# A change to a kernel

A Trainium2 kernel in raw Bass. Each change is traced through the code before it is run; then its result is given, and at the end why.

## The inputs

The reference program's inputs, by name, type and shape:

~~~text
L0_attn_x: float32 [16, 256, 256]
L0_attn_wq_codes: float32 [256, 2048]
L0_attn_wq_scales: float32 [8, 2048]
L0_attn_bq: float32 [2048]
L0_attn_wk_codes: float32 [256, 2048]
L0_attn_wk_scales: float32 [8, 2048]
L0_attn_bk: float32 [2048]
L0_attn_wv_codes: float32 [256, 2048]
L0_attn_wv_scales: float32 [8, 2048]
L0_attn_bv: float32 [2048]
L0_attn_wo_codes: float32 [2048, 256]
L0_attn_wo_scales: float32 [64, 256]
L0_attn_bo: float32 [256]
L0_ffn_gate_weight: float32 [64, 256]
L0_ffn_Wg: float32 [64, 176, 256]
L0_ffn_Wu: float32 [64, 176, 256]
L0_ffn_Wd: float32 [64, 256, 176]
L0_ffn_Sg: float32 [352, 256]
L0_ffn_Su: float32 [352, 256]
L0_ffn_Sd: float32 [256, 352]
~~~

## The kernel

This version passes the check below. Parts that the changes do not touch are left out, as marked.

~~~python
from contextlib import ExitStack
import concourse.bass as bass
from concourse import mybir
F32 = mybir.dt.float32
F16 = mybir.dt.float16
U32 = mybir.dt.uint32
I32 = mybir.dt.int32
ALU = mybir.AluOpType
ACT = mybir.ActivationFunctionType
AX = mybir.AxisListType.X
NP = 8
NH = 16
# ... lines 13 to 27 left out
GROUPS = (6, 7, 0, 1, 2, 3, 4, 5)
BATCH = ((0, 1), (2, 3), (4, 5, 6), (7, 8, 9), (10, 11, 12), (13, 14, 15))
# ... lines 30 to 34 left out
POOL_LAST = ("s0 s1 s2 s3 s4 s5 s6 s7 x0 x1 s9 x2 s11 x3 s13 x4 s15 x5 x6 x7 "
             "x8 x10 x12 x14").split()
SUMMED = [int(n[1:]) for n in POOL_LAST if n[0] == "s"]
S95, SO95 = 1024.0, 64.0
SL = S95 * SO95
DVE_LAST = "b0 b1 b2 b3 b4 v9 b5 v11 v13 v15".split()
EPS = 1e-5
RSQRT_MAGIC = float(0x5F3759DF)
# ... lines 43 to 49 left out
NB = 6
# ... lines 51 to 124 left out
def tail_work(who, chain, work):
    for name in TAIL_ORDER[who].split():
# ... lines 127 to 146 left out
class Chain:
# ... lines 148 to 150 left out
    def step(self, engine, slot, fn, waits=(), alone=False):
        before = self.n
        self.n += 1
        if self.tail is not None and slot in (self.tail, self.tail + 101):
            slot = self.tail + self.tails
            self.tails += 1
        def run(eng):
            if not alone:
                eng.wait_ge(self.sem, before)
            for s, v in waits:
                eng.wait_ge(s, v)
            fn(eng).then_inc(self.sem, 1)
        self.plan[engine].setdefault(slot, []).append(run)
        return self.n
    def place(self, engine, fn):
        self.plan[engine].setdefault(self.tail + self.tails, []).append(fn)
        self.tails += 1
def build(nc, x, wc, wsc, wo_c, wo_s, bqkv, bo, gateT, sguT, sdT, ewT, ewd, out):
    ctx = ExitStack()
    with ctx:
# ... lines 171 to 174 left out
        bank = [ctx.enter_context(nc.psum_tensor(f"bank{i}", [128, 512], F32)) for i in range(8)]
        bS, bV, bO, bACC, bP0, bP1 = bank[0:2], bank[2], bank[3], bank[4:6], bank[6], bank[7]
# ... lines 177 to 231 left out
        fMV = Af[:, 192:256].rearrange("p (t n) -> p t n", t=32)
        fNW = Af[:, 256:384].rearrange("p (k t) -> p k t", k=4)
# ... lines 234 to 236 left out
        grec = sb("grec", [128, 4])
# ... lines 238 to 267 left out
        sgh = take(1408, F16).rearrange("p (l m c n) -> p l m c n", l=2, m=2, c=2)
        sdh = take(768, F16).rearrange("p (l j n) -> p l j n", l=2, j=3)
        sl = take(1024).rearrange("p (b n) -> p b n", b=2)
        af = take(1024).rearrange("p (b n) -> p b n", b=2)
        ah = take(3072, F16).rearrange("p (b l j n) -> p b l j n", b=2, l=2, j=3)
        yst = take(2048).rearrange("p (b t n) -> p b t n", b=2, t=4)
        shared_end = at[0]
        BE = take(NB * ROW).rearrange("p (b n) -> p b n", b=NB)
        BT = take(2 * 192).rearrange("p (b n) -> p b n", b=2)
        sl2 = take(2 * 192).rearrange("p (b n) -> p b n", b=2)
        ac2 = take(2 * 192).rearrange("p (b j n) -> p b j n", b=2, j=2)
        OW = take(4 * 256).rearrange("p (b n) -> p b n", b=4)
        OUT95 = take(256)
        OUTH = take(256, F16).rearrange("p (l n) -> p l n", l=2)
        identS = take(128)
        LB = take(ROW)
        assert at[0] <= 16384
        assert 8192 <= shared_end
        fin = [a.rearrange("p (k t n) -> p k t n", k=2, t=4) for a in
               [RB[:, k * 2048:(k + 1) * 2048] for k in range(4)] +
               [HTf[:, 0:2048], HTf[:, 2048:4096], Wf[:, 4224:4224 + 2048], Wf[:, 4224 + 2048:4224 + 4096]]]
        x1 = [SCf[:, 0:1024].rearrange("p (t n) -> p t n", t=4), SSf[:, 0:1024].rearrange("p (t n) -> p t n", t=4),
              XN[:, :, :], P[:, :, :].rearrange("p a (b n) -> p (a b) n", n=D)] + [X[:, g, :, :] for g in range(4)]
        def flat(a, dims):
            return a.rearrange(dims).bitcast(F32)
        HW = [HTf[:, k * 1216:(k + 1) * 1216] for k in range(5)]
        WHOLE = {**{k: RB[:, k * 1216:(k + 1) * 1216] for k in range(6)}, 6: take(1216), 7: HW[0], 8: HW[1], 9: HW[2],
                 10: SCf[:, 0:1216], 15: RT[:, 0, :, :].rearrange("p t c -> p (t c)")[:, 0:1216], 16: HW[3], 17: HW[4]}
        EG = {b: a[:, 0:704] for b, a in WHOLE.items()}
        ED = {b: a[:, 704:1216] for b, a in WHOLE.items()}
        XNf, Pf = XN[:, :, :].rearrange("p t n -> p (t n)"), P[:, :, :].rearrange("p a n -> p (a n)")
        EG[11], ED[11] = SSf[:, 0:704], XNf[:, 0:512]
        EG[12], ED[12] = Pf[:, 0:704], XNf[:, 512:1024]
        EG[13], ED[13] = flat(PH[:, :, :, :], "p b l n -> p (b l n)")[:, 0:704], flat(O[:, :, :], "p l n -> p (l n)")
        EG[14], ED[14] = flat(PT[:, :, :, :, :, :], "p b l t c q -> p (b l t c q)")[:, 0:704], Af[:, 512:1024]
        assert len(EG) == NRING and at[0] <= 16384 and 5 * 1216 <= LATE * 1024
        W95T = Wf[:, 0:2048].bitcast(F16)
        YL = {g: HTf[:, g * 1024:(g + 1) * 1024].rearrange("p (t n) -> p t n", t=4) for g in range(LATE, NP)}
        wix = sb("wix", [96, NB, 1], U32)
# ... lines 307 to 313 stand in the diff
        s_pt = [sem(f"s_pt{i}") for i in range(NPT)]
        s_x1 = [sem(f"s_x1{i}") for i in range(2)]
        s_sc = [sem(f"s_sc{i}") for i in range(2)]
        s_ew = [sem(f"s_ew{i}") for i in range(NRING)]
        s_be = [sem(f"s_be{i}") for i in range(NB)]
        s_ya = [sem(f"s_ya{i}") for i in range(2)]
        s_o95 = [sem(f"s_o95{i}") for i in range(4)]
        s_ys = [sem(f"s_ys{i}") for i in range(2)]
        s_fl = [sem(f"s_fl{i}") for i in range(NP)]
        plan = {k: {} for k in ("pe", "act", "dve", "pool", "sp")}
        XC, PO, LC = Chain(s["xc"], plan), Chain(s["po"], plan), Chain(s["lc"], plan)
        PRO = -1
        END = NU + TAIL_AT + 3
        PO.tail = END
        def mean_var(which, at):
            return bACC[0][:, 8:16].rearrange("p (t n) -> p t n", n=2) if at is first else MV[which]
        def stats(ch, which, at, src, waits=()):
            v, y, a, b = (NW[which][:, k, :] for k in range(4))
            if at is first:
                v, b = bACC[0][:, 0:4], bACC[0][:, 4:8]
            mv = mean_var(which, at)
            def bn(t):
                return lambda eng: eng.bn_stats(ST[which][:, t, :], src(t))
            def bns(eng):
                for t in range(4):
                    r = bn(t)(eng)
                return r
            def ag(eng):
                for t in range(4):
                    r = eng.bn_aggr(mv[:, t, :], ST[which][:, t, :])
                return r
            if at is whole:
                yield ch.step("dve", at("dve"), bns, waits)
            else:
                for t in range(4):
                    yield ch.step("dve", at("dve"), bn(t), () if t else waits, alone=t > 0)
            yield ch.step("dve", at("dve"), ag)
            yield ch.step("dve", at("dve"), lambda e: e.tensor_scalar(v, mv[:, :, 1], EPS, None, ALU.add))
            yield ch.step("dve", at("dve"), lambda e: e.tensor_scalar(y.bitcast(I32), v.bitcast(I32), -0.5, RSQRT_MAGIC,
                                                                ALU.mult, ALU.add))
            for k in range(3):
# ... lines 355 to 358 left out
                yield ch.step("dve", at("dve"), lambda e: e.scalar_tensor_tensor(out=y, in0=b, scalar=1.5, in1=y,
                                                                           op0=ALU.add, op1=ALU.mult))
        def normal(ch, which, at, dst, src, waits=()):
# ... lines 362 to 365 left out
            def one(t):
                return lambda eng: eng.activation(dst(t), src(t), ACT.Identity, bias=NW[which][:, 3, t:t + 1],
# ... lines 368 to 372 left out
            if at is whole:
                n = ch.n
                def two(eng):
                    for t in range(2, 4):
                        r = eng.tensor_scalar(dst(t), src(t), NW[which][:, 1, t:t + 1], NW[which][:, 3, t:t + 1],
                                              ALU.mult, ALU.add)
# ... lines 379 to 433 left out
        def x_jobs(bp):
# ... lines 435 to 446 left out
            if bp:
                ready = halves(XC, at, lambda c: XN[:, :, c * 128:(c + 1) * 128], lambda l, c: XH[:, l, c, :, :],
                               [(s["tx"], 32 * (bp - 1))])
                def turned(eng, l):
                    eng.wait_ge(s["xc"], ready)
                    eng.wait_ge(s["k"], 16 * (bp - 1))
                    turn_rows(eng, XT[:, bp % 2, l, :, :], XH[:, l, :, :, :], s["tx"])
                for l in range(2):
                    plan["sp"].setdefault(begin + TURN_X[l], []).append(lambda e, l=l: turned(e, l))
                xt_ready[bp] = (s["tx"], 32 * bp)
# ... lines 457 to 466 left out
        def w_job(n):
# ... lines 468 to 499 left out
            def check(eng):
                eng.wait_ge(s["wl"], n + 1)
                if n:
                    eng.wait_ge(s["lf"], n)
                eng.activation(unused[:, :], lo, ACT.Abs, accum_out=lowsum[:, n:n + 1]).then_inc(s["lf"], 1)
# ... lines 505 to 510 left out
        def flag_jobs():
            def rows(eng):
                eng.wait_ge(s["lf"], 32)
# ... lines 514 to 520 left out
        def post_jobs(bp):
# ... lines 522 to 527 left out
            for h in range(2):
                acc_free[(bp, h)] = PO.step(
                    "dve", END - 1 if last and h == 0 else at("dve"),
                    lambda e, h=h: e.scalar_tensor_tensor(out=A[:, 2 * h:2 * h + 2, :],
# ... lines 532 to 534 left out
                                                          op0=ALU.mult, op1=ALU.add),
                    [(s["wo"], (bp + 1) * 32 - 1 + h), (s["cd"], 16 * 2), (s["th"], 32 * bp)])
# ... lines 537 to 542 left out
            for t in range(0, 4, n):
                PO.step(who, at(who), lambda e, t=t, n=n: e.tensor_tensor(
                    X[:, g, t:t + n, :], X[:, g, t:t + n, :], A[:, t:t + n, :], ALU.add), alone=not last and t > 0)
# ... lines 546 to 548 left out
            if bp >= 2:
                w = [(s_sc[rt], 16 * 24 * (bp // 2)), (s["hd"], 32 * (bp - 1))]
# ... lines 551 to 554 left out
            def store(eng, h, n=n):
                eng.wait_ge(s["po"], n)
                if bp and h == 0:
                    eng.wait_ge(s["hd"], 32 * bp)
                eng.dma_start(rows(Hd, h), RT[:, rt, 2 * h:2 * h + 2, 0:D]).then_inc(s["hd"], 16)
# ... lines 560 to 567 left out
            if last:
                banks = (bP1, bO)
                def last_turn(eng, c, n=n):
# ... lines 571 to 575 left out
                    r.then_inc(s["lt"], 1)
                def last_high(eng, c):
                    eng.wait_ge(s["lt"], c + 1)
                    eng.activation(HT[:, bp, 0, c, :], banks[c][:, :], ACT.Copy, scale=SX).then_inc(s["lh"], 1)
# ... lines 580 to 583 left out
                for c in range(2):
                    PO.step("dve", at("dve"), lambda e, c=c: e.scalar_tensor_tensor(
                        out=HT[:, bp, 1, c, :], in0=banks[c][:, :], scalar=SX, in1=HT[:, bp, 0, c, :],
                        op0=ALU.mult, op1=ALU.subtract), [(s["lh"], c + 1)], alone=c > 0)
                ht_ready[bp] = (s["po"], PO.n)
            else:
                ready = halves(PO, at, lambda c: RT[:, rt, :, c * 128:(c + 1) * 128], lambda l, c: AH[:, l, c, :, :])
                def turned(eng, l):
# ... lines 592 to 594 left out
                    turn_rows(eng, HT[:, bp, l, :, :], AH[:, l, :, :, :], s["th"])
                for l in range(2):
                    plan["sp"].setdefault(base + TURN_P[l], []).append(lambda e, l=l: turned(e, l))
                ht_ready[bp] = (s["th"], 32 * (bp + 1))
# ... lines 599 to 607 left out
            PO.step("pe", pe_at(0), logits, [k_read(pe_at(0)), (s["c0"], 4), ht_ready[bp]])
            lg = bP1[:, :].rearrange("p (t l e) -> p t e l", t=4, l=2)
            n = PO.step("dve", at("dve"), lambda e: e.tensor_reduce(Sx[:, :, :], lg, AX, ALU.add))
# ... lines 611 to 613 left out
            def gexp(eng):
                for t in range(4):
                    r = eng.activation(Sx[:, t, :], Sx[:, t, :], ACT.Exp, bias=gm1[:, t:t + 1],
# ... lines 617 to 646 left out
            PO.step("dve", at("dve"), lambda e: e.reciprocal(grec[:, :], gsum[:, :]))
            PO.step("dve", at("dve"), lambda e: e.tensor_tensor(
                weights, weights, grec[:, :].unsqueeze(2).broadcast_to([128, 4, E]), ALU.mult))
# ... lines 650 to 660 left out
            def place_rows(eng, n=picked):
                eng.wait_ge(s["po"], n)
                eng.wait_ge(*k_read(pe_at(1)))
                pos(eng).then_inc(s["lp"], 1)
# ... lines 665 to 668 left out
            PO.step("dve", at("dve"), lambda e: e.scalar_tensor_tensor(
                out=C1[:, :, :], in0=pp, scalar=-float(E), in1=K64[:, :].unsqueeze(1).broadcast_to([128, 4, E]),
                op0=ALU.mult, op1=ALU.add), [(s["lp"], bp + 1)])
# ... lines 672 to 674 left out
            ranked = PO.step("dve", at("dve"), lambda e: e.tensor_scalar(
                ix[:, rt, :, :].rearrange("p t k -> p (t k)"), c8[:, :, :].rearrange("p t k -> p (t k)"),
                -1.0, 8192.0, ALU.mult, ALU.add), w)
# ... lines 678 to 681 left out
            for t in range(4):
                for k in range(6):
                    def scatter(eng, t=t, k=k, n=ranked):
                        if (bp, t * 6 + k) in REST:
                            eng.wait_ge(s["saf"], REST[bp, t * 6 + k])
                        eng.wait_ge(s["po"], n)
                        eng.wait_ge(s["bi"], 16 * NBZ)
# ... lines 689 to 696 left out
            if not last:
                PO.step("dve", at("dve"), lambda e: e.tensor_reduce(
                    Ms[:, :], M[:, :, :].rearrange("p t e -> p e t"), AX, ALU.add))
                PO.step("dve", at("dve"), lambda e: e.tensor_tensor(MC[:, :], MC[:, :], Ms[:, :], ALU.add))
            PO.step("dve", at("dve"), lambda e: e.scalar_tensor_tensor(
                out=Lt[:, :, :], in0=tid[:, 4 * bp:4 * bp + 4].unsqueeze(2).broadcast_to([128, 4, E]), scalar=1.0,
                in1=M[:, :, :], op0=ALU.add, op1=ALU.mult))
            PO.step("dve", at("dve"), lambda e: e.tensor_reduce(
                Ls[:, :], Lt[:, :, :].rearrange("p t e -> p e t"), AX, ALU.max))
            PO.step("dve", at("dve"), lambda e: e.tensor_tensor(L[:, :], L[:, :], Ls[:, :], ALU.max))
        x_jobs(0)
        for n in range(32):
            w_job(n)
        for who, kinds in PROLOGUE.items():
            parts = {"x": iter(plan[who][PRO][:-6]), "w": iter(plan[who][PRO][-6:])}
            plan[who][PRO] = [next(parts[kind]) for kind in kinds]
            assert not [f for part in parts.values() for f in part]
        LOW_READY = flag_jobs()
        for bp in range(NP):
            if bp + 1 < NP:
                x_jobs(bp + 1)
            post_jobs(bp)
        A_FREE = a_free[NP - 1]
        LAST = END + 101
        PO.step("pe", LAST, lambda e: e.transpose(bP1[0:E, 0:128], L[:, :], ident[:, :]))
        PO.step("dve", LAST, lambda e: e.tensor_reduce(lmax[:, :], bP1[0:E, 0:128], AX, ALU.max))
        PO_END = PO.step("dve", LAST, lambda e: e.tensor_scalar(lix[:, :], lmax[:, :], -1.0, 0.0, ALU.add, ALU.max))
        def last_tokens(eng):
            eng.wait_ge(s["po"], PO_END)
            eng.wait_ge(s["hd"], 32 * NP)
            eng.indirect_dma_start(LB[0:E, 0:D], None, Hd, bass.IndirectOffsetOnAxis(ap=lix[:, 0:1], axis=0),
                                   bounds_check=4095, oob_is_err=False).then_inc(s["lb"], 16)
        plan["pool"][END + 100].insert(LB_AT, last_tokens)
        def last_rows(eng):
            eng.wait_ge(s["lb"], 16)
            eng.wait_ge(s["po"], PO_END)
            eng.wait_ge(s["bi"], 16 * NBZ)
            eng.dma_start(BUF[(CAP - 1) * E:CAP * E, :], LB[0:E, :]).then_inc(s["dd"], 16)
        plan["sp"].setdefault(END + 101, []).append(last_rows)
# ... lines 736 to 741 stand in the diff
        def batch_of(i):
            return [i in b for b in BATCH].index(True)
        def place(i):
            return GROUPS[i // 2], i % 2
        def run_plan(who, eng, slot, k=0, n=1):
            fs = plan[who].get(slot, [])
            for f in fs[len(fs) * k // n:len(fs) * (k + 1) // n]:
                f(eng)
        SLOTS = range(0, END)
        def at_place(who, eng):
            return lambda u, j: [f(eng) for f in plan[who].get((u, j), [])]
        def chain_run(who, eng):
            done = [0]
            def run(n):
                for k in range(done[0], n):
                    run_plan(who, eng, END + k)
                done[0] = n
            return run
        GB = ((bV, bP0), (bS[0], bS[1]), (bV, bO))
        MT = (128, 128, 96)
        SHARED = [(sgh[:, 0, m, :, :], sgh[:, 1, m, :, :], sgf[:, m, :, :]) for m in range(2)] + [
            (sdh[:, 0, 0:2, :], sdh[:, 1, 0:2, :], sdf[:, 0:2, :]), (sdh[0:96, 0, 2, :], sdh[0:96, 1, 2, :], sdf[0:96, 2, :])]
        def up_bank(k):
            return GB[k % 2 if k < 3 * LATE else 2]
        block = ctx.enter_context(nc.Block())
        @block.sync
        def _(eng):
            eng.dma_start(bqk[:, :, :], bqkv).then_inc(s["cd"], 16)
            eng.dma_start(bo1[:, :], bo.rearrange("(a n) -> a n", a=1).broadcast_to([128, D])).then_inc(s["cd"], 16)
            eng.dma_start(gTf[:, :, :], gateT.rearrange("(c p) e -> p c e", p=128)).then_inc(s["gt"], 16)
            run_plan("sp", eng, PRO)
            def turn_p(w):
                eng.wait_ge(s["pld" if w % 2 == 0 else "plp"], w // 2 + 1)
                if w >= NPT:
                    eng.wait_ge(s["pv"], w - NPT + 1)
                eng.dma_start_transpose(PTB[w % NPT].rearrange("p l t c q -> p (l t c) q"),
                                        PHB[w % NPT].rearrange("p l n -> p (l n)")).then_inc(s_pt[w % NPT], 16)
            work = {"T": turn_p, "bg": lambda *a: run_plan("sp", eng, *a)}
            for slot in SLOTS:
                slot_work("sp", slot, work)
                if BUF_ZERO_AT <= slot < BUF_ZERO_AT + 2 * NBZ and slot % 2 == 0:
# ... lines 783 to 785 left out
                    eng.dma_start(BUF[n * 256:(n + 1) * 256, :].rearrange("(k p) c -> p k c", p=128),
                                  zrow[:, :].unsqueeze(1).broadcast_to([128, 2, ROW])).then_inc(s["bi"], 16)
                if slot in SHARED_AT:
                    m, c = divmod(SHARED_AT.index(slot), 2)
                    eng.wait_ge(s["tx"], 32 * (NP - 1))
                    eng.dma_start(sgf[:, m, c, :], sguT[m, c * 128:(c + 1) * 128, :]).then_inc(s["sw"], 16)
                if slot == 232:
                    eng.wait_ge(s["xc"], XC.n)
                    eng.dma_start(sdf[:, 0:2, :], sdT[0:256, :].rearrange("(j p) n -> p j n", p=128)
                                  ).then_inc(s["sw"], 16)
                    eng.dma_start(sdf[0:96, 2, :], sdT[256:352, :]).then_inc(s["sw"], 16)
                if Y_ZERO_AT <= slot < Y_ZERO_AT + 2 * NYZ and slot % 2 == 0:
# ... lines 798 to 800 left out
                    eng.dma_start(Y[k][r * 256:(r + 1) * 256, :].rearrange("(k p) c -> p k c", p=128),
                                  zrow[:, 0:D].unsqueeze(1).broadcast_to([128, 2, D])).then_inc(s["yi"], 16)
            eng.wait_ge(s["wo"], NU)
            def expert_weights(e):
                b = e % NRING
                if e >= NRING:
                    eng.wait_ge(s["eo"], e - NRING + 1)
                elif b in (7, 8, 9, 16, 17):
                    eng.wait_ge(s["sg"], 3 * (((b - 6 if b < 10 else b - 12) * 1216 - 1) // 1024 + 1))
                eng.dma_start(EG[b], ewT[e]).then_inc(s_ew[b], 16)
                eng.dma_start(ED[b][0:88, :], ewd[e]).then_inc(s_ew[b], 16)
            def expert_rows(e):
                b = e % NB
                if e >= NB:
                    eng.wait_ge(s["eow"], e - NB + 1)
                    eng.wait_ge(s["wix"], e - NB + 1)
# ... lines 817 to 820 left out
            for e in range(3, 7):
                eng.wait_ge(s["saf"], e - 1)
                expert_weights(e)
            eng.wait_ge(s["swl"], 4)
            eng.wait_ge(s["pld"], NI)
            eng.wait_ge(s["plp"], NI)
            eng.wait_ge(s["xc"], XC.n)
            for k in range(NPT):
                eng.wait_ge(s_pt[k], 16 * len(range(k, NU, NPT)))
            eng.wait_ge(s["pv"], NU)
            eng.wait_ge(s["po"], A_FREE)
            for e in range(10, 15):
                eng.wait_ge(s["saf"], e - 5)
                expert_weights(e)
            for e in range(7, 10):
                expert_weights(e)
            eng.wait_ge(s_sc[0], 16 * 24 * 4)
            expert_weights(15)
            expert_weights(16)
            run_plan("sp", eng, END + 101)
            eng.wait_ge(s["dd"], 16)
            for k in range(2):
                eng.wait_ge(s_sc[k], 16 * 24 * 4)
            for e in range(NB):
                expert_rows(e)
            expert_weights(NRING - 1)
            for k in range(2):
                eng.wait_ge(s_x1[k], 32 * 2)
            for e in range(E):
                if e + NRING < E:
                    expert_weights(e + NRING)
                if e + NB < E:
                    expert_rows(e + NB)
                eng.wait_ge(s["eow"], e + 1)
                eng.dma_start(OUT95[e:e + 1, :], OW[CAP - 1:CAP, e % 4, :]).then_inc(s_o95[e % 4], 16)
                if 55 <= e < 59:
                    g = e - 55
                    eng.wait_ge(s["eo"], 54)
                    eng.dma_start(x1[g], Xd[g * 512:(g + 1) * 512, :].rearrange("(t p) d -> p t d", p=128)
                                  ).then_inc(s["xr"], 16)
            def load_sum(g, k):
# ... lines 862 to 873 stand in the diff
                eng.wait_ge(s["fx"], sum(1 for i in PLAIN if i < 2 * n + 2))
                if any(i < 2 * n + 2 for i in MIXED):
                    eng.wait_ge(s["fy"], sum(1 for i in MIXED if i < 2 * n + 2))
                eng.dma_start(out[g * 512:(g + 1) * 512, :].rearrange("(t p) d -> p t d", p=128), fin[g][:, 0, :, :]
                              ).then_inc(s["fo"], 16)
            eng.wait_ge(s["fo"], 16 * NP)
        @block.gpsimd
        def _(eng):
            cg = [0]
            def c(ins, wait=False):
                ins.then_inc(s["cg"], 1)
                cg[0] += 1
                if wait:
                    eng.wait_ge(s["cg"], cg[0])
            c(eng.memset(ident[:, :], 0.0), True)
            c(eng.affine_select(out=ident[:, :], in_=ident[:, :], compare_op=ALU.not_equal, fill=1.0, base=0,
                                pattern=[[-1, 128]], channel_multiplier=1))
            run_plan("pool", eng, PRO)
            c(eng.memset(tri[:, :], 1.0), True)
            c(eng.affine_select(out=tri[:, :], in_=tri[:, :], compare_op=ALU.is_gt, fill=0.0, base=0,
                                pattern=[[1, 128]], channel_multiplier=-1))
            c(eng.memset(ones[:, :], 1.0))
            for t_, pat, base, cm in ((iota8, [[1, 8]], 0, 0), (iota64, [[1, E]], 0, 0), (K64, [[-1, E]], 8192, 0),
                                      (tid, [[128, 32]], 0, 1)):
                c(eng.iota(t_[:, :], pattern=pat, base=base, channel_multiplier=cm,
                           allow_small_or_imprecise_dtypes=True))
            c(eng.memset(zrow[:, :], 0.0), True)
            c(eng.memset(zrow[:, ROW - 1:ROW], FAR))
            c(eng.memset(MC[:, :], 0.0))
            c(eng.memset(L[:, :], 0.0))
            def norm(w):
                eng.wait_ge(s["r"], w + 1)
                for t in range(2):
                    p = P[:, w % 2, t * 256:(t + 1) * 256]
                    r = eng.tensor_scalar(p, p, rr[:, w % 4, t:t + 1], SP_, ALU.mult, ALU.mult)
                r.then_inc(s["pn"], 1)
            def p_low_plain(w):
                eng.wait_ge(s["ph"], w + 1)
# ... lines 912 to 920 left out
            eng.wait_ge(s["yi"], 16 * NYZ)
            for e in range(E):
                eng.wait_ge(s["eow"], e + 1)
                eng.wait_ge(s["wix"], e + 1)
                if e >= 2:
                    eng.wait_ge(s_ya[e % 2], 16 * (e // 2))
                eng.indirect_dma_start(Y[e % 2], bass.IndirectOffsetOnAxis(ap=wix[:, e % NB, :], axis=0),
                                       OW[0:CAP, e % 4, :], None, bounds_check=4095, oob_is_err=False,
                                       compute_op=ALU.add).then_inc(s_ya[e % 2], 16)
            def last_sum(i):
# ... lines 931 to 933 left out
                eng.tensor_tensor(half(f[:, 0], h), half(f[:, 0], h), half(f[:, 1], h), ALU.add
                                  ).then_inc(s["fa"], 1)
            def last_x1(i):
                g, h = place(i)
                f = half(fin[g][:, 0], h)
                eng.wait_ge(s["fn"], PLAIN.index(i) + 1)
                if g < 4:
                    eng.wait_ge(s["xr"], 64)
                else:
                    eng.wait_ge(s["po"], PO_END)
                eng.tensor_tensor(f, f, half(x1[g], h), ALU.add).then_inc(s["fx"], 1)
# ... lines 945 to 947 left out
        def _(eng):
# ... lines 949 to 951 left out
            def proj_qk(i, m, low):
                bp, h = i // NH, i % NH
                bk_ = bP0 if m == 0 else bP1
# ... lines 955 to 1034 left out
            def shared_up(k):
                g, j = divmod(k, 3)
                M_ = MT[j]
                if k == 0:
                    eng.wait_ge(s["swl"], 2)
# ... lines 1040 to 1045 left out
                if k >= 2:
                    eng.wait_ge(s["saf"], k if k >= 3 * LATE else k - 1)
# ... lines 1048 to 1056 left out
                r.then_inc(s["sg"], 1)
# ... lines 1058 to 1065 left out
            eng.wait_ge(s["lc"], LOW_READY)
# ... lines 1067 to 1071 left out
            def shared_down(g):
                if g == 0:
                    eng.wait_ge(s["swl"], 4)
                eng.wait_ge(s["sal"], 3 * (g + 1))
                for t in range(4):
                    if t % 2 == 0:
                        if g == 0:
                            eng.wait_ge(s["po"], acc_free[(NP - 1, t // 2)])
                        else:
                            eng.wait_ge(s["sy"], 2 * (g - 1) + t // 2 + 1)
# ... lines 1082 to 1088 left out
                    r.then_inc(s["sdn"], 1)
            def w95_turn(g):
                if g == 0:
                    eng.wait_ge(s["sy"], 2 * NP)
                    eng.wait_ge(s["po"], PO_END)
                if g >= 2:
                    eng.wait_ge(s["wtc"], g - 1)
                    eng.wait_ge(s["wtl"], g - 1)
                for t in range(4):
                    r = eng.transpose(bACC[g % 2][0:E, t * 128:(t + 1) * 128], W95[:, 4 * g + t, :], ident[:, :])
                r.then_inc(s["wt"], 1)
            pe_piece = {"U": shared_up, "D": shared_down, "W": w95_turn}
            tail_work("pe", chain_run("pe", eng), pe_piece)
            def e_turn(e):
                b = e % NB
                eng.wait_ge(s_be[b], 16 * (e // NB + 1))
                if e >= 1:
                    eng.wait_ge(s["ebt"], e)
                for c in range(2):
                    r = eng.transpose(bP0[:, c * CAP:(c + 1) * CAP],
                                      BE[0:CAP, b, c * 128:(c + 1) * 128], ident[0:CAP, 0:CAP])
                r.then_inc(s["et"], 1)
            def e_up(e):
                b = e % NRING
                eng.wait_ge(s_ew[b], 32 * (e // NRING + 1))
                eng.wait_ge(s["ebt"], e + 1)
                if e >= 2:
                    eng.wait_ge(s["eac"], e - 1)
                else:
                    eng.wait_ge(s["saf"], 3 * LATE)
# ... lines 1119 to 1125 left out
                r.then_inc(s["eg"], 1)
            def e_down(e):
                b = e % NRING
                eng.wait_ge(s["eac"], e + 1)
                if e >= 1:
                    eng.wait_ge(s["eow"], e)
# ... lines 1132 to 1136 left out
                r.then_inc(s["eo"], 1)
# ... lines 1138 to 1146 left out
            eng.wait_ge(s["wtc"], NP)
            eng.wait_ge(s["wtl"], NP)
            eng.wait_ge(s["ids"], 1)
            def last_part(i, part):
                g, h = place(i)
                if i >= NL and part != "sum" and (part == "yl" or g < LATE):
                    if i - NL in MIXED:
                        eng.wait_ge(s["fy"], MIXED.index(i - NL) + 1)
                    else:
                        eng.wait_ge(s["fn"], PLAIN.index(i - NL) + 1)
                if part == "sum":
                    if i in DIRECT:
                        eng.wait_ge(s_fl[g], 32)
                    else:
                        eng.wait_ge(s["fa"], SUMMED.index(i) + 1)
# ... lines 1162 to 1171 left out
                if part == "sum":
                    r.then_inc(s["fp"], 1)
# ... lines 1174 to 1176 left out
            eng.wait_ge(s["oth"], 2)
            eng.wait_ge(s["otl"], 2)
            for i in range(NL):
                last_part(i, "over")
            for _ in range(REPEATS):
                eng.matmul(bP0[:, 256:512], ident[:, :], YL[LATE][:, 0, :], start=True, stop=True)
# ... lines 1183 to 1187 left out
        def _(eng):
            def q_out(i):
# ... lines 1190 to 1193 left out
                if i == 0:
                    eng.wait_ge(s["c0"], 2)
                eng.activation(QK[:, i % 2, 0, :], bP0[:, :], ACT.Identity, bias=bqk[:, 0, h:h + 1],
# ... lines 1197 to 1208 left out
            def o_high(i):
# ... lines 1210 to 1213 left out
                eng.activation(O[:, 0, :], bO[:, :], ACT.Identity, bias=bqk[:, 2, h:h + 1]
                               ).then_inc(s["oh"], 1)
            def exp(u):
# ... lines 1217 to 1219 left out
                for t in range(2):
                    r = eng.activation(P[:, u % 2, t * 256:(t + 1) * 256], bS[u % 2][:, t * 256:(t + 1) * 256],
                                       ACT.Exp, bias=nm0[:, u % 4, t:t + 1],
# ... lines 1223 to 1240 left out
            def shared_high(n):
                hi, f = SHARED[n][0], SHARED[n][2]
                if n == 0:
                    eng.wait_ge(s["sw"], 16 * 6)
                    eng.wait_ge(s["q"], NI)
                eng.activation(hi, f, ACT.Copy, scale=SG).then_inc(s["swh"], 1)
            def act_silu(k):
                g, j = divmod(k, 3)
                eng.wait_ge(s["sg"], k + 1)
                if k >= 2:
                    eng.wait_ge(s["saf"], k - 1)
                eng.activation(sl[0:MT[j], k % 2, :], up_bank(k)[0][0:MT[j], :], ACT.Silu, scale=1.0 / (SX * SG)
                               ).then_inc(s["ssl"], 1)
            def act_high(k):
                g, j = divmod(k, 3)
                eng.wait_ge(s["saf"], k + 1)
                if g >= 2:
                    eng.wait_ge(s["sdn"], 4 * (g - 1))
                eng.activation(ah[0:MT[j], g % 2, 0, j, :], af[0:MT[j], k % 2, :], ACT.Copy).then_inc(s["sah"], 1)
# ... lines 1260 to 1262 left out
            def act_down(n):
                g, h = divmod(n, 2)
                eng.wait_ge(s["sdn"], 4 * g + 2 * h + 2)
# ... lines 1266 to 1268 left out
                eng.activation(y[:, 2 * h:2 * h + 2, :].rearrange("p t n -> p (t n)"), bACC[h][:, :],
                               ACT.Copy, scale=1.0 / (SA * SG)).then_inc(s["sy"], 1)
                if h and g < LATE:
                    eng.wait_ge(s["sy"], 2 * (g + 1))
                    eng.dma_start(Y[0][g * 512:(g + 1) * 512, :].rearrange("(t p) d -> p t d", p=128),
                                  yst[:, g % 2, :, :]).then_inc(s_ys[g % 2], 16)
            tail_work("act", chain_run("act", eng), {"s": act_silu, "h": act_high, "y": act_down})
            def w95_out(g):
                eng.wait_ge(s["wt"], g + 1)
                eng.activation(W95T[0:E, g * 512:(g + 1) * 512], bACC[g % 2][0:E, :], ACT.Copy, scale=S95
                               ).then_inc(s["wtc"], 1)
                if g == 0:
                    eng.activation(identS[:, :], ident[:, :], ACT.Copy, scale=SL).then_inc(s["ids"], 1)
            def e_silu(e):
                eng.wait_ge(s["eg"], e + 1)
                if e >= 2:
                    eng.wait_ge(s["eac"], e - 1)
                eng.activation(sl2[0:88, e % 2, :], bS[e % 2][0:88, 0:192], ACT.Silu).then_inc(s["esl"], 1)
            def e_out(e):
                eng.wait_ge(s["eo"], e + 1)
                if e >= 4:
                    eng.wait_ge(s_ya[e % 2], 16 * (e // 2 - 1))
                    eng.wait_ge(s_o95[e % 4], 16 * (e // 4))
                eng.activation(OW[0:CAP, e % 4, :], bP1[0:CAP, 0:256], ACT.Copy,
                               scale=BE[0:CAP, e % NB, D + e:D + e + 1]).then_inc(s["eow"], 1)
            for e in range(E + 2):
                if 0 <= e - 1 < E:
                    e_silu(e - 1)
                if 0 <= e - 2 < E:
                    e_out(e - 2)
                if e - 1 in INTO and INTO[e - 1][0] == "U":
                    act_high(INTO[e - 1][1])
                if e in INTO:
                    what, n = INTO[e]
                    if what == "U":
                        act_silu(n)
                    elif what == "D":
                        act_down(2 * n)
                        act_down(2 * n + 1)
                    else:
                        w95_out(n)
            for k in range(4):
                eng.wait_ge(s_o95[k], 16 * E // 4)
# ... lines 1312 to 1319 stand in the diff
                        eng.wait_ge(s["xr"], 64)
                    else:
                        eng.wait_ge(s["po"], PO_END)
                for t in range(2):
                    c, k = 2 * i + t, 2 * h + t
                    if i in MIXED:
                        r = eng.activation(x1[g][:, k, :], x1[g][:, k, :], ACT.Identity, bias=fNW[:, 3, c:c + 1])
                    else:
                        r = eng.activation(fin[g][:, 0, k, :], LB_[i % NL][:, t * 256:(t + 1) * 256],
                                           ACT.Identity, bias=fNW[:, 3, c:c + 1], scale=fNW[:, 1, c:c + 1])
                r.then_inc(s["fb"] if i in MIXED else s["fn"], 1)
        @block.vector
        def _(eng):
            eng.wait_ge(s["cd"], 16 * 2)
            eng.tensor_scalar(bqk[:, 0, :], bqk[:, 0, :], SCALE, None, ALU.mult).then_inc(s["c0"], 1)
            eng.tensor_scalar(bqk[:, 2, :], bqk[:, 2, :], SO, None, ALU.mult).then_inc(s["c0"], 1)
            run_plan("dve", eng, PRO)
            def k_out(i):
                h = i % NH
                eng.wait_ge(s["k"], i + 1)
                if i >= 2:
                    eng.wait_ge(s["S"], 2 * i - 2)
                eng.tensor_scalar(QK[:, i % 2, 1, :], bP1[:, :], 1.0 / (SX * SW), bqk[:, 1, h:h + 1],
                                  ALU.mult, ALU.add).then_inc(s["kl"], 1)
            def v_low(j):
                eng.wait_ge(s["vh"], j + 1)
                eng.scalar_tensor_tensor(out=V[:, j // 4 % 2, 1, j % 4, :], in0=bV[:, :], scalar=SV / (SX * SW),
                                         in1=V[:, j // 4 % 2, 0, j % 4, :], op0=ALU.mult, op1=ALU.subtract
                                         ).then_inc(s["vl"], 1)
            for i in range(FIRST["K"]):
                k_out(i)
            for j in range(FIRST["V"]):
                v_low(j)
            eng.wait_ge(s["gt"], 16)
            eng.tensor_scalar(gT[:, 0, :, :], gTf[:, :, :], SG, None, ALU.mult).then_inc(s["c0"], 1)
            eng.wait_ge(s["c0"], 3)
            eng.scalar_tensor_tensor(out=gT[:, 1, :, :], in0=gTf[:, :, :], scalar=SG, in1=gT[:, 0, :, :],
                                     op0=ALU.mult, op1=ALU.subtract).then_inc(s["c0"], 1)
            def recip(w):
                eng.wait_ge(s["e"], w + 1)
                eng.reciprocal(rr[:, w % 4, :], rs[:, w % 4, :]).then_inc(s["r"], 1)
# ... lines 1361 to 1376 left out
            def o_low(i):
                h = i % NH
                eng.wait_ge(s["oh"], i + 1)
                eng.scalar_tensor_tensor(out=O[:, 1, :], in0=bO[:, :], scalar=bqk[:, 2, h:h + 1],
                                         in1=O[:, 0, :], op0=ALU.add, op1=ALU.subtract
# ... lines 1382 to 1385 left out
            def shared_low(n):
                hi, lo, f = SHARED[n]
                eng.wait_ge(s["swh"], n + 1)
                eng.scalar_tensor_tensor(out=lo, in0=f, scalar=SG, in1=hi, op0=ALU.mult, op1=ALU.subtract
                                         ).then_inc(s["swl"], 1)
            def dve_af(k):
                j = k % 3
                if k >= 2:
                    eng.wait_ge(s["sal"], k - 1)
                eng.wait_ge(s["ssl"], k + 1)
                eng.scalar_tensor_tensor(out=af[0:MT[j], k % 2, :], in0=up_bank(k)[1][0:MT[j], :],
                                         scalar=SA / (SX * SG), in1=sl[0:MT[j], k % 2, :],
                                         op0=ALU.mult, op1=ALU.mult).then_inc(s["saf"], 1)
            def dve_low(k):
                g, j = divmod(k, 3)
                eng.wait_ge(s["sah"], k + 1)
                eng.tensor_tensor(ah[0:MT[j], g % 2, 1, j, :], af[0:MT[j], k % 2, :],
                                  ah[0:MT[j], g % 2, 0, j, :], ALU.subtract).then_inc(s["sal"], 1)
            work.update({"lo_w": shared_low, "a": dve_af, "l": dve_low})
            for u in SLOTS:
                slot_work("dve", u, work)
            tail_work("dve", chain_run("dve", eng), {"a": dve_af, "l": dve_low})
            def e_rows(e):
                eng.wait_ge(s["et"], e + 1)
                if e >= 2:
                    eng.wait_ge(s["eg"], e - 1)
                eng.tensor_copy(BT[:, e % 2, :], bP0[:, 0:192]).then_inc(s["ebt"], 1)
                if e >= NB:
                    eng.wait_ge(s_ya[e % 2], 16 * ((e - NB) // 2 + 1))
                eng.tensor_copy(wix[:, e % NB, :], BE[0:CAP, e % NB, ROW - 1:ROW]).then_inc(s["wix"], 1)
            def e_act(e):
                eng.wait_ge(s["esl"], e + 1)
                if e >= 2:
                    eng.wait_ge(s["eo"], e - 1)
                eng.tensor_tensor(ac2[0:88, e % 2, :, :].rearrange("p j n -> p (j n)"), bS[e % 2][0:88, 192:384],
                                  sl2[0:88, e % 2, :], ALU.mult).then_inc(s["eac"], 1)
            def w95_low(g):
                eng.wait_ge(s["wtc"], g + 1)
                eng.scalar_tensor_tensor(out=W95T[E:2 * E, g * 512:(g + 1) * 512], in0=bACC[g % 2][0:E, :],
                                         scalar=S95, in1=W95T[0:E, g * 512:(g + 1) * 512],
                                         op0=ALU.mult, op1=ALU.subtract).then_inc(s["wtl"], 1)
            for e in range(E + 1):
                if e < E:
                    e_rows(e)
                if e >= 1:
                    e_act(e - 1)
                if e - 1 in INTO and INTO[e - 1][0] == "U":
                    dve_low(INTO[e - 1][1])
                if e in INTO and INTO[e][0] == "U":
                    dve_af(INTO[e][1])
                if e in INTO and INTO[e][0] == "W":
                    w95_low(INTO[e][1])
            eng.wait_ge(s["oth"], 1)
# ... lines 1439 to 1444 stand in the diff
                fd[0] += 1
                eng.wait_ge(s["fd"], fd[0])
            def last_stats(n):
                for i in BATCH[n]:
                    eng.wait_ge(s["fp"], i + 1)
                    for t in range(2):
                        r = eng.bn_stats(fST[i // 2][:, i % 2 * 2 + t, :], LB_[i % NL][:, t * 256:(t + 1) * 256])
                step(r)
# ... lines 1453 to 1467 stand in the diff
                g, h = place(i)
                eng.wait_ge(s["fb"], MIXED.index(i) + 1)
                for t in range(2):
                    c, k = 2 * i + t, 2 * h + t
                    r = eng.scalar_tensor_tensor(out=fin[g][:, 0, k, :], in0=LB_[i % NL][:, t * 256:(t + 1) * 256],
                                                 scalar=fNW[:, 1, c:c + 1], in1=x1[g][:, k, :],
                                                 op0=ALU.mult, op1=ALU.add)
                r.then_inc(s["fy"], 1)
            for name in DVE_LAST:
                (last_stats if name[0] == "b" else last_mixed)(int(name[1:]))
def kernel(**inputs):
    import numpy as _np
    import concourse.bacc as _bacc
    from concourse import mybir as _mybir
    from concourse.bass_utils import run_bass_kernel_spmd as _run
    g = {k: _np.asarray(v) for k, v in inputs.items()}
    at = lambda n: g["L0_attn_" + n]
    ff = lambda n: g["L0_ffn_" + n]
    gu = _np.stack([ff("Wg"), ff("Wu")], 1)
    arrays = {
        "in_x": at("x").reshape(4096, 256),
        "in_wc": _np.stack([at("wq_codes"), at("wk_codes"), at("wv_codes")]),
        "in_ws": _np.repeat(_np.stack([at("wq_scales"), at("wk_scales"), at("wv_scales")]), 32, axis=1),
        "in_oc": at("wo_codes"),
        "in_os": _np.repeat(at("wo_scales"), 32, axis=0),
        "in_b": _np.stack([at("bq"), at("bk"), at("bv")]).reshape(3, 16, 128).transpose(2, 0, 1),
        "in_bo": at("bo"),
        "in_gate": ff("gate_weight").T,
        "in_sgu": _np.stack([ff("Sg").T, ff("Su").T]),
        "in_sd": ff("Sd").T,
        "in_ewT": gu.reshape(64, 2, 176, 2, 128).transpose(0, 4, 1, 3, 2).reshape(64, 128, 704),
        "in_ewd": ff("Wd").reshape(64, 256, 2, 88).transpose(0, 3, 2, 1).reshape(64, 88, 512),
    }
    arrays = {k: _np.ascontiguousarray(v) for k, v in arrays.items()}
    nc = _bacc.Bacc("TRN2", target_bir_lowering=False, num_devices=1)
    args = [nc.dram_tensor(k, a.shape, _mybir.dt.from_np(a.dtype), kind="ExternalInput").ap()
            for k, a in arrays.items()]
    out = nc.dram_tensor("out_0", (4096, 256), _mybir.dt.float32, kind="ExternalOutput").ap()
# ... lines 1506 to 1508 left out
~~~

## The check

Each version is built for the chip and then run in the instruction-level simulator with its race detector on. The run must end, and the outputs must be finite and agree with the reference within bounds. A version can fail by a data race, a semaphore race, a deadlock, NaN or inf, wrong values, a read of memory that it has not written, or a refusal by the build. The simulator fills memory that was never written with NaN and refuses most reads of bytes that still belong to an earlier tile.

## Change 1, to the kernel above

~~~diff
--- before.py
+++ after.py
@@ -307,7 +307,7 @@
         lmax = sb("lmax", [64, 1])
         lix = sb("lix", [64, 1], U32)
         names = ("c0 cg cd gt S e r rs pn ph pld plp pv oh ol wo q ql k kl v vh vl xc po wm wh wl "
-                 "lf lc tx th lt lh lp xr fo hd bi yi dd lb sw swh swl sg ssl saf sah sal sdn sy et ebt eg esl eac eo eow wix wt wtc wtl ids oth otl fa fp fd fs fn fb fx fy").split()
+                 "lf lc tx th lt lh lp xr fo hd bi yi dd lb sw swh swl sg ssl saf sah sal sdn sy et ebt eg esl eac eo eow wix wt wtc wtl ids oth otl ep fv fq fa fp fd fs fn fb fx fy").split()
         s = {n: sem(f"s_{n}") for n in names + ["mx"]}
         s_x = [sem(f"s_x{i}") for i in range(4)]
         s_st = [sem(f"s_st{i}") for i in range(NST)]
@@ -736,6 +736,7 @@
         LB_ = (bACC[0], bACC[1], bV, bO, bS[0], bS[1], bP1)
         NL = len(LB_)
         root = bP0[:, 0:64].rearrange("p (k t) -> p k t", k=2)
+        eps_s = grec[:, 0:1]
         MV_ = bP0[:, 128:192].rearrange("p (t n) -> p t n", n=2)
         def half(a, h):
             return a[:, 2 * h:2 * h + 2, :].rearrange("p t n -> p (t n)")
@@ -862,12 +863,10 @@
                 eng.dma_start(fin[g][:, k, :, :], Y[k][g * 512:(g + 1) * 512, :].rearrange(
                     "(t p) d -> p t d", p=128)).then_inc(s_fl[g], 16)
             eng.wait_ge(s_ya[0], 16 * 32)
-            for g in GROUPS[0:2]:
-                load_sum(g, 0)
+            load_sum(GROUPS[0], 0)
             eng.wait_ge(s_ya[1], 16 * 32)
-            for g in GROUPS[0:2]:
-                load_sum(g, 1)
-            for g in GROUPS[2:]:
+            load_sum(GROUPS[0], 1)
+            for g in GROUPS[1:]:
                 for k in range(2):
                     load_sum(g, k)
             for n, g in enumerate(GROUPS):
@@ -1312,8 +1311,16 @@
             for k in range(2):
                 eng.activation(OUTH[k * E:(k + 1) * E, 0, :], OUT95[0:E, :], ACT.Copy, scale=SO95
                                ).then_inc(s["oth"], 1)
+            def last_root(n):
+                c0, c1 = 2 * BATCH[n][0], 2 * BATCH[n][-1] + 2
+                eng.wait_ge(s["fv"], n + 1)
+                eng.activation(root[:, 0, c0:c1], MV_[:, c0:c1, 1], ACT.Sqrt, bias=eps_s[:, :]).then_inc(s["fq"], 1)
+            eng.wait_ge(s["ep"], 1)
+            eng.activation(grec[:, 1:2], eps_s[:, :], ACT.Sqrt)
             for i in range(2 * NP):
                 g, h = place(i)
+                if i == BATCH[batch_of(i)][0]:
+                    last_root(batch_of(i))
                 eng.wait_ge(s["fs"], batch_of(i) + 1)
                 if i in MIXED:
                     if g < 4:
@@ -1439,6 +1446,7 @@
             for k in range(2):
                 eng.scalar_tensor_tensor(out=OUTH[k * E:(k + 1) * E, 1, :], in0=OUT95[0:E, :], scalar=SO95,
                                          in1=OUTH[0:E, 0, :], op0=ALU.mult, op1=ALU.subtract).then_inc(s["otl"], 1)
+            eng.memset(eps_s[:, :], EPS * SL * SL).then_inc(s["ep"], 1)
             fd = [0]
             def step(ins):
                 ins.then_inc(s["fd"], 1)
@@ -1453,15 +1461,16 @@
                 c0, c1 = 2 * BATCH[n][0], 2 * BATCH[n][-1] + 2
                 for c in range(c0, c1):
                     r = eng.bn_aggr(MV_[:, c, :], fST[c // 4][:, c % 4, :])
-                step(r)
-                v, b = (root[:, k, c0:c1] for k in range(2))
-                y, bias = fNW[:, 1, c0:c1], fNW[:, 3, c0:c1]
-                step(eng.tensor_scalar(v, MV_[:, c0:c1, 1], EPS * SL * SL, None, ALU.add))
-                step(eng.tensor_scalar(y.bitcast(I32), v.bitcast(I32), -0.5, RSQRT_MAGIC, ALU.mult, ALU.add))
-                for k in range(3):
-                    step(eng.tensor_tensor(b, v, y, ALU.mult))
-                    step(eng.scalar_tensor_tensor(out=b, in0=b, scalar=-0.5, in1=y, op0=ALU.mult, op1=ALU.mult))
-                    step(eng.scalar_tensor_tensor(out=y, in0=b, scalar=1.5, in1=y, op0=ALU.add, op1=ALU.mult))
+                r.then_inc(s["fv"], 1)
+                eng.wait_ge(s["fv"], n + 1)
+                q, v = (root[:, k, c0:c1] for k in range(2))
+                y, b, bias = fNW[:, 1, c0:c1], fNW[:, 2, c0:c1], fNW[:, 3, c0:c1]
+                eng.tensor_scalar(v, MV_[:, c0:c1, 1], EPS * SL * SL, None, ALU.add)
+                eng.wait_ge(s["fq"], n + 1)
+                step(eng.reciprocal(y, q))
+                step(eng.tensor_tensor(b, v, y, ALU.mult))
+                step(eng.scalar_tensor_tensor(out=b, in0=b, scalar=-0.5, in1=y, op0=ALU.mult, op1=ALU.mult))
+                step(eng.scalar_tensor_tensor(out=y, in0=b, scalar=1.5, in1=y, op0=ALU.add, op1=ALU.mult))
                 eng.scalar_tensor_tensor(out=bias, in0=MV_[:, c0:c1, 0], scalar=-1.0, in1=y, op0=ALU.mult, op1=ALU.mult
                                          ).then_inc(s["fs"], 1)
             def last_mixed(i):
~~~

### Trace

1. Hunks in order.
 - Names: semaphores `ep`, `fv`, `fq` are added.
 - Setup: `eps_s = grec[:, 0:1]`, an SBUF column. `root` is `bP0[:, 0:64]` and `MV_` is `bP0[:, 128:192]`, both unchanged.
 - SP: the loads go group by group through `load_sum`, on `s_fl[g]` and `fin`.
 - ACT: `last_root(n)` waits `fv`, reads `MV_`, writes `root[:, 0]` and increments `fq`. A warm-up Sqrt writes `grec[:, 1:2]`. Each batch's first half calls `last_root`.
 - DVE: a memset of `eps_s` increments `ep`.
 - DVE: the magic seed and three Newton rounds become Sqrt, reciprocal and one round. `b` moves to `fNW[:, 2]`, and `q` is `root[:, 0]`.

2. Semaphores. The named ones number 28 + 38 + 11 = 77, plus `mx`. The printed arrays add 4 (`s_x`), 2, 2, 18 at the ring's 18 entries, 6, 2, 4, 2 and 8, with `NST` and `NPT` unseen. That is about 130 against the 256 on the core, of which some are reserved, so there is likely room.

3. SP order. `GROUPS[0]` is 6. The run is load(6,0), wait `s_ya[1]` >= 512, load(6,1), then load(7,0), load(7,1), load(0,0), and so on. Both `s_ya` waits still precede every load they guarded. Each `s_fl[g]` still receives two increments of 16, and the direct consumer waits 32. The destinations are separate `fin[g]` slices. The inner waits of `load_sum` are left out, but the move only delays group 7.

4. `grec` reuse. Can the memset overwrite a live `grec`? Its last users are the DVE reciprocal and the `weights` multiply in the PO chain. The DVE then waits on `po` before later PO steps such as the `lmax` reduce, and `tail_work` ends before the memset. That orders the memset after them. ACT waits `ep` >= 1 before reading `eps_s`. The warm-up Sqrt writes column 1, which nobody reads afterwards. The memset writes all 128 rows of column 0, so the bias is written before use, and `[128, 1]` fp32 is a legal bias operand.

5. Arithmetic. Sqrt forms q = sqrt(var + EPS·SL²), and the reciprocal gives y = 1/q. Then b = v·y, b = -0.5·b·y and y = (b + 1.5)·y, which is one Newton round with v = var + EPS·SL². The bias becomes -mean·y. The formula is right. The Sqrt error measured in the ScalarE page is at most 58 ULP, and one round shrinks it further. v is positive thanks to the epsilon.

6. Operands. `fNW[:, 2]` is `Af[:, 320:352]`. Printed readers use only indices 1 and 3, so index 2 is free, and batches use distinct columns. `tensor_tensor(b, v, y)` has one PSUM input, v. The bias instruction takes `MV_` from PSUM and y from SBUF. ACT writes fp32 to PSUM, which is legal.

7. Same-engine ordering for v. `tensor_scalar(v, ...)` no longer increments anything. Its reader is `tensor_tensor(b, v, y)`, issued after `step(eng.reciprocal(y, q))` waits for the reciprocal's own completion. VectorE's queue is strict FIFO, so that completion covers the earlier `tensor_scalar` too. The read is covered.

8. Deadlock. Batch 0 is (0, 1).
 - DVE waits `fp` 2, then `fv` reaches 1. ACT's `last_root(0)` increments `fq` to 1, the DVE continues, and `fs` reaches 1. ACT then does i = 0 and 1.
 - Middle, b4 = (10, 11, 12): the DVE needs `fq` 5, so ACT must have finished 7, 8 and 9. Entry 9 is mixed, but ACT waits only for `fs` 4 and `xr` there and increments `fb`. It does not wait for v9.
 - Its sums up to i = 12 need the bank of i - 7 = 5, released by `fn`.
 - Last, b5 = (13, 14, 15): `fq` 6 needs ACT through i = 12, which needs `fs` 5, already given by b4. Sum 15 needs half 8, a plain one.
 No cycle appears.

9. Access to bP0 by PE. The `REPEATS` matmuls write `bP0[:, 256:512]`. They stand between the first `over` parts and the left-out closing lines of the PE block. The parts printed with `fp` come from `last_part`, and `LB_` does not contain bP0. If the sums follow, as the position suggests, matmuls complete in program order and `fp` covers them. The exact placement is left out, and the change does not alter it.

10. Access to bP0 by ACT and DVE. Formerly ACT read only `fNW`, `LB_` and `x1` in this tail, so of the two only the DVE used bP0. Now what orders ACT's use? For n = 0:
 - The DVE aggregates c = 0..3 into `MV_`, and `r.then_inc(s["fv"], 1)` makes `fv` = 1.
 - ACT has reached `eng.wait_ge(s["fv"], n + 1)` and is released to run `eng.activation(root[:, 0, c0:c1], MV_[:, c0:c1, 1], ACT.Sqrt, ...)`. It reads bP0 columns 129, 131, 133, 135 and writes bP0 columns 0..3, on all 128 partitions.
 - The DVE is released by its own `eng.wait_ge(s["fv"], n + 1)` and issues `eng.tensor_scalar(v, MV_[:, c0:c1, 1], ...)`. It reads the same bP0 columns and writes 32..35 of bP0.
 - The `fq` wait stands only after this `tensor_scalar`, and ACT waits for nothing that follows it.
 So the two instructions are unordered, both on bank 6, quadrants 0 to 3. Their bytes do not conflict: the shared bytes are read only and the writes are disjoint. The bank does. The Trainium skill's PSUM page says two engines on one bank and quadrant at once raise `PSUM_COLLISION`, reads against reads included, whatever the columns, and that the guard must be per bank and quadrant.

11. Middle and last batches. For n = 3, c0:c1 is 14:20, with both sides again released by `fv` = 4. For n = 5 it is 26:32, at `fv` = 6. If ACT arrives late the overlap may shift or vanish in time, but no semaphore orders the pair. The remaining DVE uses of bP0 are ordered: the reciprocal and Newton reads come after `fq`, and the next aggregation precedes the next `fv`. One pair per batch is open.

12. Weighing. Values, counts, lifetimes and progress all close. The open place is ACT's Sqrt beside the DVE's `tensor_scalar` in bP0, released by the same increment from the first batch on. A bank-level conflict is forecast there. The doubt is whether the detector judges by bank or by bytes, since by bytes the pair is harmless.

Verdict before the run: it fails with a data race (chance of passing: 27 in 100).

### Result

The version failed with a data race.

~~~text
PsumBankConflict: PSUM bank conflict (core 0): Activation READ(bank6) and the earlier DVE WRITE(bank6) both use PSUM bank 6, partitions 0-31, and nothing orders them: the earlier instruction is DVE instruction #2463 and engine Activation is only synchronized with DVE instructions through #2462.
Prior Instruction I-30023 : DVE TensorScalarPtr wait:S[s_fv]>=1 out=[dt.float32@bank6_set+32:[[512, 128], [1, 4]]] in=[dt.float32@bank6_set+129:[[512, 128], [2, 4]], 42949.67296] op0=AluOpType.add reverse0=False op1=AluOpType.bypass reverse1=False apply_transpose=False is_tensor_scalar_addr=False is_scalar_tensor_tensor=False is_tensor_tensor_scan=False negate_second_output=False 
Current Instruction I-24958 : ACT Activation wait:S[s_fv]>=1 out=[dt.float32@bank6_set:[[512, 128], [1, 4]]] in=[dt.float32@bank6_set+129:[[512, 128], [2, 4]], dt.float32@grec_set:[[4, 128], [1, 1]], 1, 0] func=ActivationFunctionType.Sqrt  update:S[s_fq]++1
~~~

## Trying a fix

Step 10 found this fault: the message's DVE write at `bank6_set+32` and ACT's `Sqrt` from column 129 both wait only for `s_fv` at 1, and `Sqrt` raises `s_fq`. The repair tried here places the `fq` wait before the DVE's `tensor_scalar`, in every batch.

~~~diff
--- before.py
+++ after.py
@@ -1466,6 +1466,6 @@
                 q, v = (root[:, k, c0:c1] for k in range(2))
                 y, b, bias = fNW[:, 1, c0:c1], fNW[:, 2, c0:c1], fNW[:, 3, c0:c1]
+                eng.wait_ge(s["fq"], n + 1)
                 eng.tensor_scalar(v, MV_[:, c0:c1, 1], EPS * SL * SL, None, ALU.add)
-                eng.wait_ge(s["fq"], n + 1)
                 step(eng.reciprocal(y, q))
                 step(eng.tensor_tensor(b, v, y, ALU.mult))
~~~

With `fq` awaited first, every DVE access to bP0 after the aggregation follows ACT's Sqrt, and the next Sqrt follows the next `fv`. Sqrt itself needs only `fv`, so no cycle is added. `v` is still covered by the wait on the later reciprocal. What remains is a fault in left-out lines, such as another user of `grec` or `fNW[:, 2]`, or a value outside its bound; both look unlikely. Chance of passing: 88 in 100.

The patched version passed the check.

The run confirms that waiting for `fq` before the `tensor_scalar` closes the conflict in every batch; the patched version was not run on a chip. The patch cures the fault and keeps the whole change, giving up only the overlap of `tensor_scalar` with Sqrt. Alternatively, `tensor_scalar` could carry the `fv` increment, after a separate wait for the aggregation; that form was not run.

## Why change 1 failed

The rule is on the PSUM page of the Trainium skill: order between two engines is owed per bank × quadrant, whatever the columns, and reads count too.

In the passing kernel a similar `tensor_scalar` on bP0 stood in the tail, but no printed ACT instruction there touched that bank; of ACT and the DVE, only the DVE used it.

A chip is exposed to `PSUM_COLLISION`, with wrong reads or dropped writes, whenever the two overlap in time; how often they would is not run.

The trace in hindsight. The forecast was right, and by the right cause. Step 10 decided it, and its columns match the message's offsets, steps and counts. Recounted: 28 + 49 = 77 names; batch 3 gives 14:20 and batch 5 gives 26:32.

The first result settles the doubt in step 12: between two engines in PSUM the detector judges by bank and quadrant, not by bytes. It reports only the first batch's pair; the later batches run the same code. The patched version leaves `v` without an increment of its own and passes, which bears out step 7. One clause of step 3 is false: no inner waits of `load_sum` are left out. Its body starts at line 862, where the diff's context prints it whole, and it is a single `dma_start`. Step 9 rested partly on left-out lines, the place of the sums.

To carry over. When work on a PSUM tile moves from one engine to a second, list every access of the first engine to that bank between the increment that releases the second and the wait for its answer. Each needs an order by bank and quadrant, even when the columns are disjoint or only read.
